# A change to a kernel

A Trainium2 kernel in Tile. Each change is traced through the code before it is run; then its result is given, and at the end why.

## The inputs

From the reference program:

~~~python
kernel_name = 'mk_seq_postln_d1_jaxref_r4_9e87a6'
_drawn_inputs = setup_inputs
def setup_inputs(seed: int=0):
    np.random.seed(seed)
    _w = jnp.asarray
    def _L0_attn_setup():
        import jax, jax.numpy as jnp
        import numpy as np
        B, T, C = (64, 64, 256)
        N_HEAD, HEAD_SIZE, KV_RANK = (16, 64, 128)
        BLOCK_SIZE = 64
        key = jax.random.key(seed)
        ks = jax.random.split(key, 5)
        HD = N_HEAD * HEAD_SIZE
        def init(k, shape):
            fan_in = shape[0]
            bound = 1.0 / np.sqrt(fan_in)
            return jax.random.uniform(k, shape, jnp.float32, -bound, bound)
        return {'x': jax.random.normal(ks[0], (B, T, C), jnp.float32), 'w_kv_down': init(ks[1], (C, KV_RANK)), 'w_kv_up': init(ks[2], (KV_RANK, 2 * HD)), 'w_q': init(ks[3], (C, HD)), 'w_out': init(ks[4], (HD, C))}
    _L0_attn_in = _L0_attn_setup()
    def _L0_ffn_setup():
        import jax, jax.numpy as jnp
        import numpy as np
        DIM = 256
        NUM_EXPERTS = 8
        HIDDEN = 1024
        CAP_FACTOR = 2.0
        B, S = (4, 512)
        key = jax.random.key(seed)
        ks = jax.random.split(key, 6)
        scale_r = 1.0 / np.sqrt(DIM)
        scale_1 = 1.0 / np.sqrt(DIM)
        scale_2 = 1.0 / np.sqrt(HIDDEN)
        return {'x': jax.random.normal(ks[0], (B, S, DIM), dtype=jnp.float32), 'router_w': jax.random.uniform(ks[1], (NUM_EXPERTS, DIM), jnp.float32, -scale_r, scale_r), 'w1': jax.random.uniform(ks[2], (NUM_EXPERTS, DIM, HIDDEN), jnp.float32, -scale_1, scale_1), 'b1': jax.random.uniform(ks[3], (NUM_EXPERTS, HIDDEN), jnp.float32, -scale_1, scale_1), 'w2': jax.random.uniform(ks[4], (NUM_EXPERTS, HIDDEN, DIM), jnp.float32, -scale_2, scale_2), 'b2': jax.random.uniform(ks[5], (NUM_EXPERTS, DIM), jnp.float32, -scale_2, scale_2)}
    _L0_ffn_in = _L0_ffn_setup()
    _d = {'L0_attn_x': _L0_attn_in['x'], 'L0_attn_w_kv_down': _L0_attn_in['w_kv_down'], 'L0_attn_w_kv_up': _L0_attn_in['w_kv_up'], 'L0_attn_w_q': _L0_attn_in['w_q'], 'L0_attn_w_out': _L0_attn_in['w_out'], 'L0_ffn_router_w': _L0_ffn_in['router_w'], 'L0_ffn_w1': _L0_ffn_in['w1'], 'L0_ffn_b1': _L0_ffn_in['b1'], 'L0_ffn_w2': _L0_ffn_in['w2'], 'L0_ffn_b2': _L0_ffn_in['b2']}
    _x0 = _d['L0_attn_x']
    _d['L0_attn_x'] = jax.random.normal(jax.random.fold_in(jax.random.key(seed), 1), (8, 1024, 256), dtype=_x0.dtype)
    del _x0
    return _d
def setup_inputs(seed=0):
    import zlib
    import numpy as np
    out = dict(_drawn_inputs(seed))
    spreads = {}
    factors = {'L0_attn_w_kv_down': 3.317,
     'L0_attn_w_kv_up': 3.225,
     'L0_attn_w_q': 8.0,
     'L0_attn_w_out': 3.342,
     'L0_ffn_b1': 8.0,
     'L0_ffn_b2': 8.0}
    for name, (base, spread) in spreads.items():
        noise = np.random.default_rng([zlib.crc32(name.encode()), seed]).standard_normal(out[name].shape)
        drawn = base * np.exp(spread * noise) if base else spread * noise
        out[name] = jnp.asarray(drawn.astype(out[name].dtype))
    for name, factor in factors.items():
        out[name] = (out[name] * factor).astype(out[name].dtype)
    return out
~~~

## The kernel

This version passes the check below.

~~~python
import math
import numpy as np
import concourse.bacc as bacc
import concourse.bass as bass
import concourse.tile as tile
from concourse import mybir
from concourse.bass import ts
from concourse.bass_isa import ReduceOp
from concourse.bass_utils import run_bass_kernel_spmd
from concourse.masks import make_identity
from concourse._compat import with_exitstack
F32 = mybir.dt.float32
F32R = mybir.dt.float32r
F16 = mybir.dt.float16
BF16 = mybir.dt.bfloat16
I32 = mybir.dt.int32
AF = mybir.ActivationFunctionType
ALU = mybir.AluOpType
AX = mybir.AxisListType
PSUM = bass.MemoryType.PSUM
DRAM = bass.MemoryType.DRAM
P = 128
EPS = 1e-5
TCKW = {}
EB = 5
EB1 = 3
DLY = 7
HI_DVE = ()
HI_POOL = ()
AB = 4
FQ = -4
KAT = (11, 12)
QAT = (13, 14)
TOK_AT = 2
BB = 4
P16B = (2, 2)
PTB = (2, 3)
ORDER = (0, 4, 1, 5, 2, 6, 3, 7)
class Split:
    def __init__(self, hi, lo):
        self.hi, self.lo = hi, lo
    def __getitem__(self, key):
        return Split(self.hi[key], self.lo[key])
def mm3(nc, out, w, x, first=True, last=True):
    nc.tensor.matmul(out, lhsT=w.hi, rhs=x.hi, start=first, stop=False)
    nc.tensor.matmul(out, lhsT=w.hi, rhs=x.lo, start=False, stop=False)
    nc.tensor.matmul(out, lhsT=w.lo, rhs=x.hi, start=False, stop=last)
@with_exitstack
def attention_phase(ctx, tc, x, w_down, w_up, w_q, w_out, router_w, x1_d, acc_d, cst):
    nc = tc.nc
    NB, T, C = x.shape
    R = w_down.shape[1]
    HD = w_q.shape[1]
    D = 64
    NPAIR = HD // P
    NQ = T // P
    NCK = C // P
    NG = NQ // 2
    E = router_w.shape[0]
    LN_P = 15 * math.log(2.0)
    wp = ctx.enter_context(tc.tile_pool(name="wp", bufs=1))
    sb = ctx.enter_context(tc.tile_pool(name="sb", bufs=2))
    sm = ctx.enter_context(tc.tile_pool(name="sm", bufs=2))
    ps_s = ctx.enter_context(tc.tile_pool(name="ps_s", bufs=2, space=PSUM))
    ps_y = ctx.enter_context(tc.tile_pool(name="ps_y", bufs=1, space=PSUM))
    ps_m = ctx.enter_context(tc.tile_pool(name="ps_m", bufs=2, space=PSUM))
    ident = cst["ident"]
    mask = wp.tile([P, T], BF16, tag="mask", name="mask")
    nc.gpsimd.memset(mask, 0.0)
    nc.gpsimd.affine_select(
        mask[:, T - P :], mask[:, T - P :], pattern=[[-1, P]], compare_op=ALU.is_ge, fill=1e30, base=0, channel_multiplier=1
    )
    wmax = wp.tile([P, 1], F32, tag="wmax", name="wmax")
    def split_weight(name, src, rows, cols, step):
        hi = wp.tile([P, rows, cols], F32R, tag=name + "h", name=name + "h")
        lo = wp.tile([P, rows, cols], F32R, tag=name + "l", name=name + "l")
        for r in range(rows):
            for c in range(0, cols, step):
                t = sb.tile([P, step], F32, tag="e", name=f"{name}_{r}_{c}", bufs=EB)
                nc.sync.dma_start(t, src[ts(r, P), c : c + step])
                nc.vector.tensor_copy(hi[:, r, c : c + step], t)
                nc.vector.tensor_tensor(lo[:, r, c : c + step], t, hi[:, r, c : c + step].bitcast(F32), ALU.subtract)
        return Split(hi, lo)
    wd = split_weight("wd", w_down, NCK, R, R)
    dram = ctx.enter_context(tc.tile_pool(name="wdram", bufs=1, space=DRAM))
    NGR = NPAIR // 2
    wqk_d = [dram.tile([P, 2, 3, P], F32R, tag=f"wqk{p}", name=f"wqk_d{p}") for p in range(NPAIR)]
    wo_d = [dram.tile([P, 2, C], F32R, tag=f"wo{p}", name=f"wo_d{p}") for p in range(NPAIR)]
    wv_d = [dram.tile([P, 2, 256], F32R, tag=f"wv{g}", name=f"wv_d{g}") for g in range(NGR)]
    wmaxs = wp.tile([P, NGR], F32, tag="wmaxs", name="wmaxs")
    def store_split(dst, srcs, name, mx=None):
        n = sum(w for _, w in srcs)
        t = sb.tile([P, n], F32, tag="e", name="ws" + name, bufs=EB)
        o = 0
        for src, w in srcs:
            nc.sync.dma_start(t[:, o : o + w], src)
            o += w
        hl = sb.tile([P, 2, n], F32R, tag="A", name="wh" + name, bufs=AB)
        nc.scalar.copy(hl[:, 0, :], t)
        nc.vector.tensor_tensor(hl[:, 1, :], t, hl[:, 0, :].bitcast(F32), ALU.subtract)
        if mx is not None:
            nc.vector.tensor_reduce(mx, t, AX.X, ALU.max, apply_absolute_value=True)
        nc.gpsimd.dma_start(dst.rearrange("p s n -> p (s n)").bitcast(F32), hl.rearrange("p s n -> p (s n)").bitcast(F32))
    for p in range(NPAIR):
        srcs = [(w_q[ts(c, P), ts(p, P)], P) for c in range(NCK)] + [(w_up[:, ts(p, P)], P)]
        store_split(wqk_d[p].rearrange("p s k n -> p s (k n)"), srcs, f"qk{p}")
        store_split(wo_d[p], [(w_out[ts(p, P), :], C)], f"o{p}")
        if p % 2 == 0:
            g = p // 2
            store_split(wv_d[g], [(w_up[:, HD + g * 256 : HD + (g + 1) * 256], 256)], f"v{g}", wmaxs[:, g : g + 1])
    def fetch(d, tag, shape, name):
        t = sb.tile(shape, F32R, tag=tag, name=name)
        r = "p s k n -> p (s k n)" if len(shape) == 4 else "p s n -> p (s n)"
        nc.scalar.dma_start(t.rearrange(r).bitcast(F32), d.rearrange(r).bitcast(F32))
        return Split(t[:, 0], t[:, 1])
    def fetch_qk(b, p, st):
        st["wqk", p] = fetch(wqk_d[p], "wqk", [P, 2, 3, P], f"wqk{b}_{p}")
    def fetch_o(b, p, st):
        st["wo", p] = fetch(wo_d[p], "wo", [P, 2, C], f"wo{b}_{p}")
    def fetch_v(b, g, st):
        st["wv", g] = fetch(wv_d[g], "wv", [P, 2, 256], f"wv{b}_{g}")
    rwT = wp.tile([P, NCK, E], F32, tag="rwT", name="rwT")
    rw_sb = sb.tile([E, C], F32, tag="e", name="rw_sb", bufs=EB)
    nc.sync.dma_start(rw_sb, router_w)
    for c in range(NCK):
        pt = ps_m.tile([P, 512], F32, tag="m", name=f"rwt{c}")
        nc.tensor.transpose(pt[:, :E], rw_sb[:, ts(c, P)], ident[:E, :E])
        nc.vector.tensor_copy(rwT[:, c, :], pt[:, :E])
    nc.vector.tensor_reduce(wmax, wmaxs, AX.X, ALU.max)
    wmax_all = wp.tile([P, 1], F32, tag="wmax_all", name="wmax_all")
    nc.gpsimd.partition_all_reduce(wmax_all, wmax, channels=P, reduce_op=ReduceOp.max)
    def load_x(b, st):
        st["xT"] = Split(
            sb.tile([P, NCK, T], F32R, tag="xTh", name=f"xTh{b}", bufs=1),
            sb.tile([P, NCK, T], F32R, tag="xTl", name=f"xTl{b}", bufs=1),
        )
        st["lat"] = Split(
            sb.tile([P, T], F32R, tag="lath", name=f"lath{b}", bufs=1),
            sb.tile([P, T], F32R, tag="latl", name=f"latl{b}", bufs=1),
        )
    def unit_x(b, st, n):
        xt = sb.tile([P, 4, C], F32, tag="e", name=f"xt{b}_{n}", bufs=EB)
        nc.scalar.dma_start(xt, x[b, ts(n, 512), :].rearrange("(t p) c -> p t c", p=P))
        for c in range(NCK):
            pt = ps_m.tile([P, 512], F32, tag="m", name=f"xp{b}_{n}_{c}")
            for j in range(4):
                nc.tensor.transpose(pt[:, ts(j, P)], xt[:, j, ts(c, P)], ident)
            hi = st["xT"].hi[:, c, ts(n, 512)]
            nc.scalar.copy(hi, pt)
            nc.vector.tensor_tensor(st["xT"].lo[:, c, ts(n, 512)], pt, hi.bitcast(F32), ALU.subtract)
    def unit_lat(b, st, n):
        pl = ps_m.tile([P, 512], F32, tag="m", name=f"pl{b}_{n}")
        for c in range(NCK):
            mm3(nc, pl, wd[:, c, :], st["xT"][:, c, ts(n, 512)], c == 0, c == NCK - 1)
        hi = st["lat"].hi[:, ts(n, 512)]
        nc.scalar.copy(hi, pl)
        nc.vector.tensor_tensor(st["lat"].lo[:, ts(n, 512)], pl, hi.bitcast(F32), ALU.subtract)
    def scales(b, st):
        lm = sm.tile([P, 1], F32, tag="lm", name=f"lm{b}")
        nc.vector.tensor_reduce(lm, st["lat"].hi.bitcast(F32), AX.X, ALU.max, apply_absolute_value=True)
        lma = sm.tile([P, 1], F32, tag="lma", name=f"lma{b}")
        nc.gpsimd.partition_all_reduce(lma, lm, channels=P, reduce_op=ReduceOp.max)
        bound = sm.tile([P, 1], F32, tag="bound", name=f"bound{b}")
        nc.vector.tensor_scalar(bound, lma, wmax_all, float(R), ALU.mult, ALU.mult)
        nc.vector.tensor_scalar(bound, bound, 2.0**-90, 2.0**90, ALU.max, ALU.min)
        nc.vector.tensor_single_scalar(bound.bitcast(I32), bound.bitcast(I32), 0x7F800000, ALU.bitwise_and)
        vs = sm.tile([P, 1], F32, tag="vs", name=f"vs{b}")
        nc.vector.tensor_scalar(vs.bitcast(I32), bound.bitcast(I32), -1.0, float((254 + 14) << 23), ALU.mult, ALU.add)
        ys = sm.tile([P, 1], F32, tag="ys", name=f"ys{b}")
        nc.vector.tensor_scalar(ys.bitcast(I32), vs.bitcast(I32), -1.0, float(254 << 23), ALU.mult, ALU.add)
        st["vs"], st["ys"] = vs, ys
    def unit_v(b, g, st, t):
        if t == 0:
            st["v", g] = sb.tile([P, NQ, 4, P], F16, tag="v", name=f"v{b}_{g}")
        v = st["v", g]
        pv = ps_m.tile([P, 2, 256], F32, tag="m", name=f"pv{b}_{g}_{t}")
        for j in range(2):
            mm3(nc, pv[:, j, :], st["lat"][:, ts(t + j, P)], st["wv", g])
        src = pv.rearrange("p b (h d) -> p (b h) d", h=4)
        hi = v[:, t : t + 2, :, 0:D].rearrange("p b h d -> p (b h) d")
        lo = v[:, t : t + 2, :, D:P].rearrange("p b h d -> p (b h) d")
        nc.scalar.activation(hi, src, AF.Copy, scale=st["vs"])
        nc.vector.scalar_tensor_tensor(lo, src, st["vs"], hi, ALU.mult, ALU.subtract)
    def own(h):
        return slice(h * D, h * D + D)
    def other(h):
        return slice(D - h * D, 2 * D - h * D)
    def unit_q(b, p, st, n):
        if n == 0:
            st["A", p] = [sb.tile([P, T], F32R, tag="A", name=f"A{b}_{p}_{h}", bufs=AB) for h in range(2)]
        A = st["A", p]
        s = ts(n, 512)
        pq = ps_m.tile([P, 512], F32, tag="m", name=f"pq{b}_{p}_{n}")
        for c in range(NCK):
            mm3(nc, pq, st["wqk", p][:, c, :], st["xT"][:, c, s], c == 0, c == NCK - 1)
        for h in range(2):
            nc.scalar.activation(A[h][own(h), s], pq[own(h), :], AF.Copy, scale=-0.125)
            nc.vector.scalar_tensor_tensor(
                A[h][other(h), s], pq[own(h), :], -0.125, A[h][own(h), s].bitcast(F32), ALU.mult, ALU.subtract
            )
    def unit_k(b, p, st, n):
        if n == 0:
            st["B", p] = [sb.tile([P, T], F32R, tag="B", name=f"B{b}_{p}_{h}", bufs=BB) for h in range(2)]
            st["kl", p] = sb.tile([P, T], F32R, tag="kl", name=f"kl{b}_{p}")
        B, kl = st["B", p], st["kl", p]
        s = ts(n, 512)
        pk = ps_m.tile([P, 512], F32, tag="m", name=f"pk{b}_{p}_{n}")
        mm3(nc, pk, st["wqk", p][:, 2, :], st["lat"][:, s])
        for h in range(2):
            nc.scalar.copy(B[h][own(h), s], pk[own(h), :])
            nc.vector.tensor_tensor(kl[own(h), s], pk[own(h), :], B[h][own(h), s].bitcast(F32), ALU.subtract)
            nc.scalar.dma_start(B[h][other(h), s].bitcast(F32), B[h][own(h), s].bitcast(F32))
    def probs(tag, i, name, bufs):
        big = i >= NQ // 2
        t = sb.tile([P, 4 * P * (NQ if big else NQ // 2)], F16, tag=f"{tag}{big}", name=f"{tag}{name}_{i}", bufs=bufs[big])
        return t[:, : 4 * P * (i + 1)].rearrange("p (h k s c) -> p h k s c", h=2, s=2, c=P)
    def scores(b, p, h, i, st):
        A, B, kl = st["A", p][h], st["B", p][h], st["kl", p]
        big = i >= NQ // 2
        if h == 0:
            st["p16", i] = probs("p16", i, f"{b}_{p}", P16B)
            if i == ORDER[0]:
                st["rs", p] = sm.tile([P, NQ, 2], F32, tag="rs", name=f"rs{b}_{p}")
        p16 = st["p16", i]
        nk = (i + 1) * P
        u = f"{b}_{p}_{h}_{i}"
        S = ps_s.tile([P, T if big else 512], F32, tag="S2" if big else "S1", name=f"S{u}", bufs=2 if big else 1)
        cs = [slice(c, min(c + 512, nk)) for c in range(0, nk, 512)]
        for c in cs:
            nc.tensor.matmul(S[:, c], lhsT=A[:, ts(i, P)], rhs=B[:, c], start=True, stop=False)
        for c in cs:
            nc.tensor.matmul(S[:, c], lhsT=A[own(h), ts(i, P)], rhs=kl[own(h), c], start=False, stop=True)
        m = sm.tile([P, 2], F32, tag="stat", name=f"stat{u}", bufs=6)
        rs = st["rs", p][:, ORDER.index(i), h : h + 1]
        e = sb.tile([P, T if big else 512], F32, tag="e" if big else "e1", name=f"e{u}", bufs=EB if big else EB1)
        nc.vector.tensor_tensor_reduce(
            out=e[:, :nk], in0=S[:, :nk], in1=mask[:, T - nk :], scale=1.0, scalar=3e38, op0=ALU.add, op1=ALU.min, accum_out=m[:, 0:1]
        )
        nc.vector.tensor_scalar(m[:, 1:2], m[:, 0:1], LN_P, None, ALU.add)
        nc.scalar.activation(e[:, :nk], e[:, :nk], AF.Exp, bias=m[:, 1:2], scale=-1.0, accum_out=rs)
        hi, lo = p16[:, h, :, 0, :], p16[:, h, :, 1, :]
        eb = e[:, :nk].rearrange("p (k c) -> p k c", c=P)
        if (i, h) in HI_POOL:
            nc.gpsimd.tensor_scalar(hi, eb, 1.0, 1.0, ALU.mult, ALU.mult)
        elif (i, h) in HI_DVE:
            nc.vector.tensor_copy(hi, eb)
        else:
            nc.scalar.copy(hi, eb)
        nc.gpsimd.tensor_tensor(lo, eb, hi, ALU.subtract)
        if h == 1:
            pT = probs("pT", i, f"{b}_{p}", PTB)
            st["pT", i] = pT
            nc.sync.dma_start_transpose(pT.rearrange("p h k s q -> p (h k s) q"), p16.rearrange("p h k s c -> p (h k s c)"))
    def values(b, p, i, st):
        v = st["v", p // 2]
        pT = st["pT", i]
        n = ORDER.index(i) % 4
        if n == 0:
            st["py"] = ps_y.tile([P, 512], F32, tag="y", name=f"py{b}_{p}_{i}")
        py = st["py"][:, ts(n, P)]
        for kb in range(i + 1):
            for s, d in ((0, 0), (0, D), (1, 0)):
                for h in range(2):
                    nc.tensor.matmul(
                        py[own(h), :],
                        lhsT=v[:, kb, (p % 2) * 2 + h, d : d + D],
                        rhs=pT[:, h, kb, s, :],
                        start=kb == 0 and (s, d) == (0, 0),
                        stop=kb == i and s == 1,
                    )
    def unit_r(b, p, st, f):
        r = sm.tile([P, NQ], F32, tag="r", name=f"r{b}_{p}_{f}")
        nc.vector.reciprocal(r, st["rs", p][:, ts(f, 4), :].rearrange("p s h -> p (s h)"))
        rb = sb.tile([P, 512], F32, tag="rb", name=f"rb{b}_{p}_{f}", bufs=1)
        rb3 = rb.rearrange("p (n d) -> p n d", d=D)
        nc.gpsimd.tensor_scalar(rb3, r.unsqueeze(2).to_broadcast([P, NQ, D]), 1.0, 1.0, ALU.mult, ALU.mult)
        pr = ps_m.tile([P, 512], F32, tag="m", name=f"pr{b}_{p}_{f}")
        for j in range(4):
            nc.tensor.transpose(pr[:, ts(j, P)], rb[:, ts(j, P)], ident)
        R = sb.tile([P, 512], F32, tag="R", name=f"R{b}_{p}_{f}", bufs=1)
        nc.scalar.copy(R, pr)
        st["R", f] = R
    def unit_y(b, p, st, f):
        y = sb.tile([P, 512], F32, tag="Y", name=f"Y{b}_{p}_{f}", bufs=1)
        nc.vector.tensor_tensor(y, st["py"], st["R", f], ALU.mult)
        s = Split(
            sb.tile([P, 512], F32R, tag="yh", name=f"yh{b}_{p}_{f}"),
            sb.tile([P, 512], F32R, tag="yl", name=f"yl{b}_{p}_{f}"),
        )
        nc.gpsimd.tensor_scalar(s.hi, y, 1.0, 1.0, ALU.mult, ALU.mult)
        nc.gpsimd.tensor_tensor(s.lo, y, s.hi.bitcast(F32), ALU.subtract)
        st["y", f] = s
    def unit_out(b, p, st, f, t):
        if p == 0 and f == 0 and t == 0:
            st["acc"] = sb.tile([P, NQ, C], F32, tag="acc", name=f"acc{b}", bufs=1)
            nc.scalar.dma_start(st["acc"], x[b].rearrange("(t p) c -> p t c", p=P))
        y = st["y", f]
        po = ps_m.tile([P, 2, C], F32, tag="m", name=f"po{b}_{p}_{f}_{t}")
        for j in range(2):
            mm3(nc, po[:, j, :], y[:, ts(t + j, P)], st["wo", p])
        i0, i1 = ORDER[f * 4 + t : f * 4 + t + 2]
        acc = st["acc"][:, i0 : i1 + 1 : i1 - i0, :]
        nc.vector.scalar_tensor_tensor(acc, po, st["ys"], acc, ALU.mult, ALU.add)
    def finish(b, st):
        acc = st["acc"]
        layer_norm(nc, sm, acc, f"a{b}")
        nc.sync.dma_start(x1_d[b][1:, 0:C].rearrange("(t p) c -> p t c", p=P), acc)
        nc.scalar.dma_start(acc_d[b][1:, :].rearrange("(t p) c -> p t c", p=P), acc)
        x1T = [sb.tile([P, T], F32, tag="e", name=f"x1T{b}_{c}", bufs=EB) for c in range(NCK)]
        for c in range(NCK):
            for n in range(T // 512):
                pt = ps_m.tile([P, 512], F32, tag="m", name=f"x1p{b}_{c}_{n}")
                for j in range(4):
                    nc.tensor.transpose(pt[:, ts(j, P)], acc[:, 4 * n + j, ts(c, P)], ident)
                nc.scalar.copy(x1T[c][:, ts(n, 512)], pt)
        pl = ps_m.tile([P, NQ, E], F32, tag="m", name=f"logit{b}")
        for t in range(NQ):
            for c in range(NCK):
                nc.tensor.matmul(pl[:, t, :], lhsT=x1T[c][:, ts(t, P)], rhs=rwT[:, c, :], start=c == 0, stop=c == NCK - 1)
        mx = sm.tile([P, NQ], F32, tag="rmx", name=f"rmx{b}")
        nc.vector.tensor_reduce(mx, pl, AX.X, ALU.max)
        g = sm.tile([P, NQ, E], F32, tag="rg", name=f"rg{b}")
        nc.vector.tensor_tensor(g, pl, mx.unsqueeze(2).to_broadcast([P, NQ, E]), ALU.subtract)
        nc.scalar.activation(g, g, AF.Exp)
        nc.vector.tensor_reduce(mx, g, AX.X, ALU.add)
        nc.vector.reciprocal(mx, mx)
        G = cst["G"][:, :, ts(b, E)]
        nc.vector.tensor_tensor(G, g, mx.unsqueeze(2).to_broadcast([P, NQ, E]), ALU.mult)
        nc.sync.dma_start(x1_d[b][1:, C : C + E].rearrange("(t p) c -> p t c", p=P), G)
    states = [dict() for _ in range(NB)]
    todo = {}
    def at(step, f, *a):
        todo.setdefault(step, []).append((f, a))
    NS = 2 * NQ
    for b in range(NB):
        st = states[b]
        base = (b * NPAIR) * NS
        pre = lambda k: -100 + k if b == 0 else base - NS + k
        at(pre(-1), load_x, b, st)
        for n in range(T // 512):
            at(pre(2 * n), unit_x, b, st, n)
            at(pre(4 + n), unit_lat, b, st, n)
        at(pre(7), scales, b, st)
        for p in range(NPAIR):
            s0 = base + p * NS
            pre = lambda k: -90 + k if s0 == 0 else s0 - NS + k
            at(pre(FQ), fetch_qk, b, p, st)
            for n in range(T // 512):
                at(pre(KAT[n]), unit_k, b, p, st, n)
                at(pre(QAT[n]), unit_q, b, p, st, n)
            if p % 2 == 0:
                at(pre(8), fetch_v, b, p // 2, st)
                for t in range(0, NQ, 2):
                    at(s0 + 1 + t // 2, unit_v, b, p // 2, st, t)
            at(s0 + NS - 6, fetch_o, b, p, st)
            for f in range(2):
                s1 = s0 + f * 8 + 8
                at(s1, unit_r, b, p, st, f)
                at(s1 + DLY, unit_y, b, p, st, f)
                for t in range(0, 4, 2):
                    at(s1 + DLY + 1 + t // 2, unit_out, b, p, st, f, t)
        at(base + NPAIR * NS + DLY + 6, finish, b, st)
    total = NB * NPAIR * NS
    for s in range(min(todo), max(todo) + 1):
        if 0 <= s < total:
            b, r = divmod(s, NPAIR * NS)
            p, r = divmod(r, NS)
            scores(b, p, r % 2, ORDER[r // 2], states[b])
        d = s - DLY
        if 0 <= d < total and d % 2 == 1:
            b, r = divmod(d, NPAIR * NS)
            p, r = divmod(r, NS)
            values(b, p, ORDER[r // 2], states[b])
        for f, a in todo.get(s, []):
            f(*a)
def layer_norm(nc, sm, x, name):
    n = x.shape[1]
    mv = sm.tile([P, n, 2], F32, tag="lnmv", name="lnmv" + name)
    for t in range(n):
        st = sm.tile([P, 6], F32, tag="lnst", name=f"lnst{name}_{t}")
        nc.vector.bn_stats(st, x[:, t, :])
        nc.vector.bn_aggr(mv[:, t, :], st)
    v = sm.tile([P, n], F32, tag="lnv", name="lnv" + name)
    nc.vector.tensor_scalar(v, mv[:, :, 1], EPS, None, ALU.add)
    r = sm.tile([P, n], F32, tag="lnr", name="lnr" + name)
    nc.vector.tensor_single_scalar(r.bitcast(I32), v.bitcast(I32), 1, ALU.logical_shift_right)
    nc.vector.tensor_scalar(r.bitcast(I32), r.bitcast(I32), -1.0, float(0x5F3759DF), ALU.mult, ALU.add)
    t = sm.tile([P, n], F32, tag="lnt", name="lnt" + name)
    for _ in range(4):
        nc.vector.tensor_tensor(t, r, r, ALU.mult)
        nc.vector.tensor_tensor(t, t, v, ALU.mult)
        nc.vector.tensor_scalar(t, t, -0.5, 1.5, ALU.mult, ALU.add)
        nc.vector.tensor_tensor(r, r, t, ALU.mult)
    for k in range(n):
        nc.vector.tensor_scalar(x[:, k, :], x[:, k, :], mv[:, k, 0:1], r[:, k : k + 1], ALU.subtract, ALU.mult)
@with_exitstack
def route_phase(ctx, tc, cst, NB, E, capacity):
    nc = tc.nc
    G, pos, X = cst["G"], cst["pos"], cst["X"]
    NQ = G.shape[1]
    BE = NB * E
    wk = ctx.enter_context(tc.tile_pool(name="wk", bufs=1))
    ps = ctx.enter_context(tc.tile_pool(name="ps_r", bufs=1, space=PSUM))
    ones = wk.tile([P, P], F16, tag="ones", name="ones")
    nc.gpsimd.memset(ones, 1.0)
    tri = wk.tile([P, P], F16, tag="tri", name="tri")
    nc.gpsimd.memset(tri, 1.0)
    nc.gpsimd.affine_select(tri, tri, pattern=[[1, P]], compare_op=ALU.is_gt, fill=0.0, base=0, channel_multiplier=-1)
    row = wk.tile([P, NQ], F32, tag="row", name="row")
    nc.gpsimd.iota(row, pattern=[[P, NQ]], base=1, channel_multiplier=1, allow_small_or_imprecise_dtypes=True)
    def over(a, n):
        return a.unsqueeze(1).to_broadcast([P, NQ, n])
    def count(ge, n, name):
        c = ps.tile([P, n], F32, tag="cnt" + name, name="cnt" + name)
        for t in range(NQ):
            nc.tensor.matmul(c, lhsT=ones, rhs=ge[:, t, :], start=t == 0, stop=t == NQ - 1)
        return c
    HALF = BE // 2
    halves = [slice(k * HALF, (k + 1) * HALF) for k in range(2)]
    thr = wk.tile([P, BE], F32, tag="thr", name="thr")
    nc.vector.memset(thr, 0.0)
    cand = wk.tile([P, BE], F32, tag="cand", name="cand")
    ok = wk.tile([P, BE], I32, tag="ok", name="ok")
    ge = wk.tile([P, NQ, BE], F16, tag="ge", name="ge")
    for bit in range(29, -1, -1):
        for k, s in enumerate(halves):
            nc.vector.tensor_single_scalar(cand[:, s].bitcast(I32), thr[:, s].bitcast(I32), 1 << bit, ALU.bitwise_or)
            nc.vector.tensor_tensor(ge[:, :, s], G[:, :, s], over(cand[:, s], HALF), ALU.is_ge)
            c = count(ge[:, :, s], HALF, str(k))
            nc.vector.tensor_single_scalar(ok[:, s], c, float(capacity), ALU.is_ge)
            nc.vector.copy_predicated(thr[:, s], ok[:, s], cand[:, s])
    def prefix(z, name):
        r = ps.tile([P, NQ, BE], F32, tag="pre", name=name, bufs=2)
        nc.tensor.matmul(r, lhsT=tri, rhs=z[:, 1:, :], start=True, stop=False)
        for j in range(2, NQ):
            nc.tensor.matmul(r[:, j:, :], lhsT=ones, rhs=z[:, 1 : NQ + 1 - j, :], start=False, stop=False)
        nc.tensor.matmul(r, lhsT=ones, rhs=z[:, :NQ, :], start=False, stop=True)
        return r
    gt, eq = ge, wk.tile([P, NQ + 1, BE], F16, tag="eq", name="eq")
    nc.vector.memset(eq[:, 0, :], 0.0)
    nc.vector.tensor_tensor(gt, G, over(thr, BE), ALU.is_gt)
    c = count(gt, BE, "g")
    need = wk.tile([P, BE], F32, tag="need", name="need")
    nc.vector.tensor_scalar(need, c, -1.0, float(capacity), ALU.mult, ALU.add)
    nc.vector.tensor_tensor(eq[:, 1:, :], G, over(thr, BE), ALU.is_equal)
    rank = prefix(eq, "rank")
    few = wk.tile([P, NQ, BE], F16, tag="few", name="few")
    nc.vector.tensor_tensor(few, rank, over(need, BE), ALU.is_lt)
    nc.vector.tensor_tensor(few, few, eq[:, 1:, :], ALU.mult)
    sel = wk.tile([P, NQ + 1, BE], F16, tag="sel", name="sel")
    nc.vector.memset(sel[:, 0, :], 0.0)
    nc.vector.tensor_tensor(sel[:, 1:, :], few, gt, ALU.add)
    slot = prefix(sel, "slot")
    far = float(64 * P)
    q = wk.tile([P, NQ, BE], F32, tag="q", name="q")
    nc.vector.scalar_tensor_tensor(q, sel[:, 1:, :], -far, slot, ALU.mult, ALU.add)
    nc.vector.tensor_scalar(q, q, far, None, ALU.add)
    rowb = row.unsqueeze(2).to_broadcast([P, NQ, BE])
    g1 = wk.tile([P, NQ, BE], F32, tag="g1", name="g1")
    g2 = wk.tile([P, NQ, BE], F32, tag="g2", name="g2")
    nc.vector.tensor_scalar(g1, q, float(P), None, ALU.is_ge)
    nc.vector.tensor_scalar(g2, q, float(2 * P), None, ALU.is_ge)
    nc.vector.scalar_tensor_tensor(q, g1, -float(P), q, ALU.mult, ALU.add)
    nc.vector.scalar_tensor_tensor(pos, g2, -float(P), q, ALU.mult, ALU.add)
    nc.vector.tensor_tensor(X[:, :, :, 2], g2, rowb, ALU.mult)
    nc.vector.tensor_tensor(g2, g1, g2, ALU.subtract)
    nc.vector.tensor_tensor(X[:, :, :, 1], g2, rowb, ALU.mult)
    nc.vector.tensor_scalar(g1, g1, -1.0, 1.0, ALU.mult, ALU.add)
    nc.vector.tensor_tensor(X[:, :, :, 0], g1, rowb, ALU.mult)
@with_exitstack
def expert_phase(ctx, tc, w1, b1, w2, b2, x1_d, acc_d, out, cst, capacity):
    nc = tc.nc
    NB, T, C = out.shape
    E, _, H = w1.shape
    NQ, NCK, NK = T // P, C // P, H // P
    ROW = C + E
    GROUPS = [(o, min(P, capacity + 1 - o)) for o in range(0, capacity + 1, P)]
    N = capacity + 1
    ident = cst["ident"]
    wk = ctx.enter_context(tc.tile_pool(name="fw", bufs=2))
    fs = ctx.enter_context(tc.tile_pool(name="fs", bufs=2))
    sm = ctx.enter_context(tc.tile_pool(name="fsm", bufs=2))
    ps = ctx.enter_context(tc.tile_pool(name="ps_f", bufs=2, space=PSUM))
    iota = wk.tile([P, P], F16, tag="iota", name="iota", bufs=1)
    nc.gpsimd.iota(iota, pattern=[[1, P]], base=0, channel_multiplier=0, allow_small_or_imprecise_dtypes=True)
    def columns(src, n, name):
        rows = src.shape[0] * n
        t = wk.tile([rows, P], F32, tag=name + "r", name=name + "r", bufs=1)
        nc.sync.dma_start(t, src.rearrange("e (k p) -> (e k) p", p=P))
        pt = ps.tile([P, 512], F32, tag="y", name=name + "p", bufs=1)
        nc.tensor.transpose(pt[:, :rows], t, ident[:rows, :rows])
        c = wk.tile([P, rows], F32, tag=name, name=name, bufs=1)
        nc.vector.tensor_copy(c, pt[:, :rows])
        return c
    b1c, b2c = columns(b1, NK, "b1"), columns(b2, NCK, "b2")
    def weights(e):
        w1s = Split(*(wk.tile([P, NCK, H], F32R, tag="w1" + s, name=f"w1{s}{e}") for s in "hl"))
        w2s = Split(*(wk.tile([P, NK, C], F32R, tag="w2" + s, name=f"w2{s}{e}") for s in "hl"))
        steps = []
        def step(w, src, s):
            t = wk.tile([P, 1024], F32, tag="ws", name=f"ws{e}_{len(steps)}")
            hi, lo = w.hi.rearrange("p a b -> p (a b)")[:, s], w.lo.rearrange("p a b -> p (a b)")[:, s]
            nc.sync.dma_start(t if src.shape[0] == P else t.rearrange("p (k c) -> p k c", c=C), src if src.shape[0] == P else src.rearrange("(k p) c -> p k c", p=P))
            nc.scalar.copy(hi, t)
            nc.vector.tensor_tensor(lo, t, hi.bitcast(F32), ALU.subtract)
        for c in range(NCK):
            steps.append((step, (w1s, w1[e, ts(c, P), :], ts(c, H))))
        n = 1024 // C
        for k in range(0, NK, n):
            steps.append((step, (w2s, w2[e, k * P : (k + n) * P, :], slice(k * C, (k + n) * C))))
        return w1s, w2s, steps
    def indices(e, b, st):
        oh = fs.tile([P, NQ, P], F16, tag="oh", name=f"oh{e}_{b}")
        k = b * E + e
        pi = ps.tile([P, len(GROUPS)], F32, tag="i", name=f"pi{e}_{b}", bufs=1)
        for t in range(NQ):
            nc.vector.tensor_scalar(oh[:, t, :], iota, cst["pos"][:, t, k : k + 1], None, ALU.is_equal)
        for t in range(NQ):
            nc.tensor.matmul(pi, lhsT=oh[:, t, :], rhs=cst["X"][:, t, k, :], start=t == 0, stop=t == NQ - 1)
        idx = sm.tile([P, len(GROUPS)], I32, tag="idx", name=f"idx{e}_{b}", bufs=TOK_AT + 6)
        nc.vector.tensor_copy(idx, pi)
        st["idx"] = idx
    def gather(e, b, st):
        tok = fs.tile([P, len(GROUPS), ROW], F32, tag="tok", name=f"tok{e}_{b}", bufs=TOK_AT + 2)
        for g, (o, n) in enumerate(GROUPS):
            nc.gpsimd.indirect_dma_start(
                out=tok[:n, g, :],
                out_offset=None,
                in_=x1_d[b],
                in_offset=bass.IndirectOffsetOnAxis(ap=st["idx"][:n, g : g + 1], axis=0),
            )
        st["tok"] = tok
    def tokens(e, b, st):
        tok = st["tok"]
        tT = Split(*(fs.tile([P, NCK, N], F32R, tag="tT" + s, name=f"tT{s}{e}_{b}") for s in "hl"))
        for c in range(NCK):
            pt = ps.tile([P, N], F32, tag="t", name=f"pt{e}_{b}_{c}", bufs=1)
            for g, (o, n) in enumerate(GROUPS):
                nc.tensor.transpose(pt[:, o : o + n], tok[:n, g, ts(c, P)], ident[:n, :n])
            nc.scalar.copy(tT.hi[:, c, :], pt)
            nc.vector.tensor_tensor(tT.lo[:, c, :], pt, tT.hi[:, c, :].bitcast(F32), ALU.subtract)
        st["tT"] = tT
    def hidden(e, b, st, w1s):
        h = Split(*(fs.tile([P, NK, N], F32R, tag="h" + s, name=f"h{s}{e}_{b}") for s in "hl"))
        for k in range(NK):
            ph = ps.tile([P, N], F32, tag="h", name=f"ph{e}_{b}_{k}", bufs=2)
            for c in range(NCK):
                mm3(nc, ph, w1s[:, c, ts(k, P)], st["tT"][:, c, :], c == 0, c == NCK - 1)
            a = fs.tile([P, N], F32, tag="g", name=f"g{e}_{b}_{k}", bufs=3)
            nc.scalar.activation(a, ph, AF.Gelu, bias=b1c[:, e * NK + k : e * NK + k + 1], scale=1.0)
            nc.vector.tensor_copy(h.hi[:, k, :], a)
            nc.vector.tensor_tensor(h.lo[:, k, :], a, h.hi[:, k, :].bitcast(F32), ALU.subtract)
        st["h"] = h
    def outputs(e, b, st, w2s):
        h, tok, idx = st["h"], st["tok"], st["idx"]
        oT = fs.tile([P, NCK, N], F32, tag="oT", name=f"oT{e}_{b}")
        for c in range(NCK):
            po = ps.tile([P, N], F32, tag="o", name=f"po{e}_{b}_{c}", bufs=2)
            for k in range(NK):
                mm3(nc, po, w2s[:, k, ts(c, P)], h[:, k, :], k == 0, k == NK - 1)
            nc.scalar.activation(oT[:, c, :], po, AF.Identity, bias=b2c[:, e * NCK + c : e * NCK + c + 1], scale=1.0)
        yo = fs.tile([P, len(GROUPS), C], F32, tag="yo", name=f"yo{e}_{b}", bufs=4)
        for g, (o, n) in enumerate(GROUPS):
            py = ps.tile([P, 512], F32, tag="y", name=f"py{e}_{b}_{g}", bufs=1)
            for c in range(NCK):
                nc.tensor.transpose(py[:n, ts(c, P)], oT[:, c, o : o + n], ident)
            nc.vector.tensor_scalar(yo[:n, g, :], py[:n, :C], tok[:n, g, C + e : C + e + 1], None, ALU.mult)
        st["yo"] = yo
    def scatter(e, b, st, g):
        n = GROUPS[g][1]
        nc.gpsimd.indirect_dma_start(
            out=acc_d[b],
            out_offset=bass.IndirectOffsetOnAxis(ap=st["idx"][:n, g : g + 1], axis=0),
            in_=st["yo"][:n, g, :],
            in_offset=None,
            compute_op=ALU.add,
        )
    def finish(b):
        a = fs.tile([P, NQ, C], F32, tag="fin", name=f"fin{b}")
        nc.sync.dma_start(a, acc_d[b][1:, :].rearrange("(t p) c -> p t c", p=P))
        layer_norm(nc, sm, a, f"f{b}")
        nc.sync.dma_start(out[b].rearrange("(t p) c -> p t c", p=P), a)
    units = [(e, b) for e in range(E) for b in range(NB)]
    states = [dict() for _ in units]
    ws = {0: weights(0)}
    for f, a in ws[0][2]:
        f(*a)
    NGR = len(GROUPS)
    for k in range(len(units) + TOK_AT + 2 + NGR):
        if k < len(units):
            indices(*units[k], states[k])
            gather(*units[k], states[k])
        u = k - TOK_AT
        if 0 <= u < len(units):
            tokens(*units[u], states[u])
        u -= 1
        if 0 <= u < len(units):
            e, b = units[u]
            hidden(e, b, states[u], ws[e][0])
            if e + 1 < E:
                if b == 0:
                    ws[e + 1] = weights(e + 1)
                steps = ws[e + 1][2]
                n = len(steps)
                for f, a in steps[b * n // NB : (b + 1) * n // NB]:
                    f(*a)
        u -= 1
        if 0 <= u < len(units):
            e, b = units[u]
            outputs(e, b, states[u], ws[e][1])
        for g in range(NGR - 1, -1, -1):
            if 0 <= u - g < len(units):
                e, b = units[u - g]
                scatter(e, b, states[u - g], g)
                if e == E - 1 and g == NGR - 1:
                    finish(b)
@with_exitstack
def body(ctx, tc, x, w_down, w_up, w_q, w_out, router_w, w1, b1, w2, b2, out):
    nc = tc.nc
    NB, T, C = x.shape
    E = router_w.shape[0]
    capacity = T * 2 // E + 1
    cp = ctx.enter_context(tc.tile_pool(name="cst", bufs=1))
    dram = ctx.enter_context(tc.tile_pool(name="rows", bufs=1, space=DRAM))
    x1_d = [dram.tile([T + 1, C + E], F32, tag=f"x1{b}", name=f"x1_d{b}") for b in range(NB)]
    acc_d = [dram.tile([T + 1, C], F32, tag=f"acc{b}", name=f"acc_d{b}") for b in range(NB)]
    cst = {"ident": cp.tile([P, P], F32, tag="ident", name="ident")}
    make_identity(nc, cst["ident"])
    cst["G"] = cp.tile([P, T // P, NB * E], F32, tag="G", name="G")
    with tc.tile_pool(name="zero", bufs=1) as zp:
        zero = zp.tile([1, C + E], F32, tag="zero", name="zero")
        nc.vector.memset(zero, 0.0)
        for b in range(NB):
            nc.sync.dma_start(x1_d[b][0:1, :], zero)
            nc.scalar.dma_start(acc_d[b][0:1, :], zero[:, :C])
    attention_phase(tc, x, w_down, w_up, w_q, w_out, router_w, x1_d, acc_d, cst)
    with tc.tile_pool(name="slots", bufs=1) as sp:
        cst["pos"] = sp.tile([P, T // P, NB * E], F32, tag="pos", name="pos")
        cst["X"] = sp.tile([P, T // P, NB * E, 3], F16, tag="X", name="X")
        route_phase(tc, cst, NB, E, capacity)
        expert_phase(tc, w1, b1, w2, b2, x1_d, acc_d, out, cst, capacity)
_INS = [
    "L0_attn_x",
    "L0_attn_w_kv_down",
    "L0_attn_w_kv_up",
    "L0_attn_w_q",
    "L0_attn_w_out",
    "L0_ffn_router_w",
    "L0_ffn_w1",
    "L0_ffn_b1",
    "L0_ffn_w2",
    "L0_ffn_b2",
]
def kernel(**inputs):
    nc = bacc.Bacc("TRN2", target_bir_lowering=False, num_devices=1)
    arrays, args = {}, []
    for name in _INS:
        a = np.ascontiguousarray(inputs[name])
        arrays[f"in_{name}_dram"] = a
        args.append(nc.dram_tensor(f"in_{name}_dram", a.shape, mybir.dt.from_np(a.dtype), kind="ExternalInput").ap())
    args.append(nc.dram_tensor("out_0_dram", inputs[_INS[0]].shape, F32, kind="ExternalOutput").ap())
    with tile.TileContext(nc, **TCKW) as tc:
        body(tc, *args)
    r = run_bass_kernel_spmd(nc, [arrays], core_ids=[0])
    return r.results[0]["out_0_dram"]
~~~

## The check

Each version is built for the chip and then run in the instruction-level simulator with its race detector on. The run must end, and the outputs must be finite and agree with the reference within bounds. A version can fail by a data race, a semaphore race, a deadlock, NaN or inf, wrong values, a read of memory that it has not written, or a refusal by the build. The simulator fills memory that was never written with NaN and refuses most reads of bytes that still belong to an earlier tile. Tile gives a tile its slot at its first write; tiles of one tag take their slots in the order in which the code first writes them, while other ready work may be reordered; a deadlock over slots is found when the kernel is built. The race detector takes semaphore waits and drains, with what follows from them, as order. Queue order serves between TensorE's matmuls and transposes, except in the row-tile case below; on another engine it does not order a compute instruction's write after an earlier compute instruction's read, whatever the distance. It also counts as data races, when nothing orders them, two engines on one PSUM bank and 32-partition quadrant, reads included; two matmuls from different row tiles of one tiling mode into one bank and quadrant; and two Pool instructions in which different Q7 cores both read or both write the same 16 partitions, the cores being counted from each operand's start partition. A wait on an engine's compute instruction covers its earlier compute instructions. Most reads of SBUF or PSUM bytes last written under another tensor's name are refused, padding included.

## Change 1, to the kernel above

~~~diff
--- before.py
+++ after.py
@@ -29,8 +29,8 @@
 HI_POOL = ()
 AB = 4
 FQ = -4
-KAT = (11, 12)
-QAT = (13, 14)
+KAT = (0, 2)
+QAT = (4, 6)
 TOK_AT = 2
 BB = 4
 P16B = (2, 2)
~~~

### Trace

1. The single hunk edits two constants. `KAT` goes from (11, 12) to (0, 2), and `QAT` from (13, 14) to (4, 6). They set the steps at which `unit_k` and `unit_q` are issued for every batch and pair. Touched: tags "B" (4 slots), "kl" (2), "A" (4), "wqk" (2), PSUM tag "m" (2), and reads of `st["lat"]` and `st["xT"]`. No shape, operand or pool size changes.

2. Step arithmetic: `NS = 2 * NQ` = 16 and NPAIR = 8, so a batch spans 128 steps. `pre = lambda k: -90 + k if s0 == 0 else s0 - NS + k`. For a general pair, `fetch_qk` is at s0-20, `unit_k` at s0-16 and s0-14, and `unit_q` at s0-12 and s0-10. Formerly K was at s0-5 and s0-4, Q at s0-3 and s0-2.

3. Is the weight there? `st["wqk", p]` is set at s0-20, before s0-16. The previous pair's wqk is last read by its second `unit_q` at (s0-16)-10 = s0-26, so two "wqk" slots suffice. This closes on `at(pre(FQ), fetch_qk, b, p, st)`.

4. Do the "B" and "kl" slots run out? Pair p writes B at s0-16, which is the first scores step of pair p-1. Scores of p-2 ended at s0-17, and the loop calls `scores` before the todo list. Live B tiles are two of p-1 and two of p, against `BB = 4`; kl holds p-1 and p in two slots. "A" at s0-12 is likewise two plus two against `AB = 4`. The "A" uses in `store_split` come before all steps. No slot cycle shows here.

5. First batch, pair 0: `load_x` at -101, `unit_x` at -100 and -98, `unit_lat` at -96 and -95, `fetch_qk` at -94, `unit_k` at -90 and -88, `unit_q` at -86 and -84. Every producer precedes its reader, since the first batch uses offset -100 against -90.

6. Middle pair, b=0, p=3: s0=48, K at 32 and 34, Q at 36 and 38. lat and xT of batch 0 were complete before step 0, so early issue is harmless.

7. Batch 1, pair 0: base = s0 = 128. `load_x` is at 111, `unit_x` at 112 and 114, `unit_lat` at 116 and 117 (`at(pre(4 + n), unit_lat, b, st, n)`), and `scales` at 119. `unit_k` is now at 112 and 114; `unit_q` at 116 and 118. Q reads xT halves written at 112 and 114, so Q is fed.

8. Does K read lat before it exists? At 112 the call is `mm3(nc, pk, st["wqk", p][:, 2, :], st["lat"][:, s])`. `st["lat"]` was bound at 111 to fresh tiles lath1 and latl1, so Python finds the key and raises nothing. Their only writers are `nc.scalar.copy(hi, pl)` and the subtract in `unit_lat`, at 116 and 117. For n=0 the read at 112 is four steps early; for n=1 the read at 114 is three steps early.

9. Could dependency tracking reorder it? Tracking follows code order, so an earlier read and a later write give write-after-read, not read-after-write. The matmuls cannot be made to wait for `unit_lat`. The tags "lath" and "latl" have bufs=1, and that slot last held batch 0's latent under lath0 and latl0. Bytes under the new names have no writer before the read; the old bytes belong to another tile. All remaining batches b=2..7 repeat this at base-16 and base-14.

10. Could the builder find it instead, as a read of a tile without a slot? A tile gets its slot at its first write, and this read precedes that; how the builder treats it is not in the printed lines. The fault shown is the unwritten read itself.

11. Remaining places: lat of batch 0 is last needed by `unit_v` of p=6 at steps 97 to 100, and by K of p=7 at 96 and 98, before lath1 is written at 116. xT of batch 0 is last read by Q of p=7 at 102, before 112. Both close.

12. Ranking: the premature lat read for batch 1 is certain on every schedule and comes before any output comparison. Slots and weights hold. The forecast is a read of memory not written under its tile; a build-time stop on the same read is the lesser possibility.

Verdict before the run: it reads memory that it has not written, or goes out of bounds (chance of passing: 2 in 100).

### Result

The version read memory that it had not written, or went out of bounds.

~~~text
RuntimeError: Attempt to read data for sbuf tensor lath1_4160 (id: 558) accessed memory that's potentially conflicting with
  - lath0_315 (line 138, id: 61)
~~~

## Trying a fix

Step 8 found this fault: `lath1` is batch 1's latent, read by `unit_k` at 112 before `unit_lat`; `lath0` is batch 0's, as step 9 foresaw. The repair must finish the latent before base-16; moving batch preparation eight steps earlier keeps `KAT` and `QAT`.

~~~diff
--- before.py
+++ after.py
@@ -336,5 +336,5 @@
         st = states[b]
         base = (b * NPAIR) * NS
-        pre = lambda k: -100 + k if b == 0 else base - NS + k
+        pre = lambda k: -100 + k if b == 0 else base - NS - 8 + k
         at(pre(-1), load_x, b, st)
         for n in range(T // 512):
~~~

For batch 1, `unit_x` moves to 104 and 106, `unit_lat` to 108 and 109, `scales` to 111, all before K at 112. The single xT and lat slots are the risk: the old xT is last read by Q at 102, the old lat by `unit_v` at 100 and K at 98, so both are free by 104. Tile sizes and counts stay the same. A slot cycle through shared tags "e" or "m" is the remaining, smaller doubt. Chance of passing: 90 in 100.

The patched version passed the check.

The patch cures the fault in the check, and both constants stay as changed; the patched version was not run on a chip. "The repair must finish the latent before base-16" is too strict: the n=1 half is first read at base-14. The price is a narrower gap: the one xT slot is refilled at 104, after its last read at 102. The 8 is chosen for this `KAT`, and by the code 4 would do (not run): `unit_lat` would be called at 112 and 113, and in step 112 its entry stands before that of `unit_k` in `todo`.

## Why change 1 failed

The rule comes from the check and the message: most reads of bytes last written under another tensor's name are refused, and the matmul's read of `lath1` is one of them. What such a reader takes from a fresh tile therefore has to be written, in the code's order, before that reader, however many slots the tag has.

In the original kernel pair 0's K stood at 123 and 124 for batch 1, behind `unit_lat` at 116 and 117.

A chip would be harmed too (not run): by the code, pair 0 of each batch after the first would take the previous batch's latent, giving wrong keys.

The trace in hindsight. The forecast before the first run was right. Steps 8 and 9 decided it, and both hold. The numbers of step 11 also carry the repair: they show that the old xT and latent are read for the last time before the patched version refills them at 104 and at 108.

Step 10 left open whether the build would stop on a read before the first write. The message is a refusal to read data, which fits the simulator's rule. The claim in step 9 that tracking cannot make the matmuls wait for `unit_lat` was inferred from code order; the result agrees with it. The runs showed no second fault.

To carry over. When a software-pipelined stage is issued earlier, recompute its step against its producer's at a batch boundary as well as in the prologue, whose offsets (-100 and -90 here) can hide the overlap, and check which tile's bytes the slot holds at that step.
